# A change to a kernel

A Trainium2 kernel in Tile for eight cores. Each change is traced through the code before it is run; then its result is given, and at the end why.

## The inputs

From the reference program:

~~~python
kernel_name = 'mk_adaln_d1_jaxref_r4_254cea'
~~~

The reference program's inputs, by name, type and shape, before any split over the cores:

~~~text
L0_attn_x: bfloat16 [4, 2048, 256]
L0_attn_qkv_w: bfloat16 [256, 768]
L0_attn_qkv_b: bfloat16 [768]
L0_attn_out_w: bfloat16 [256, 256]
L0_attn_out_b: bfloat16 [256]
L0_ffn_gate_w: bfloat16 [16, 256]
L0_ffn_gate_bias: bfloat16 [16]
L0_ffn_w1: bfloat16 [16, 192, 256]
L0_ffn_w2: bfloat16 [16, 256, 192]
L0_ffn_w3: bfloat16 [16, 192, 256]
L0_ffn_ws1: bfloat16 [192, 256]
L0_ffn_ws2: bfloat16 [256, 192]
L0_ffn_ws3: bfloat16 [192, 256]
L0_c: bfloat16 [4, 256]
L0_wmod: bfloat16 [256, 1536]
~~~

## The kernel

This version passes the check below. Parts that the changes do not touch are left out, as marked.

~~~python
import numpy as np
import ml_dtypes
from concourse import mybir
import concourse.bass as bass
BF = mybir.dt.bfloat16
F16 = mybir.dt.float16
F32 = mybir.dt.float32
I32 = mybir.dt.int32
ACT = mybir.ActivationFunctionType
OP = mybir.AluOpType
AX = mybir.AxisListType
EN = mybir.EngineType
B, T, D = 4, 2048, 256
H, HD = 16, 16
E, I = 16, 192
NCH = 4
MT = 26
KROW = 1024.0
def input_shard_spec():
    ab = ("core_a", "core_b")
    return {"L0_attn_x": (ab, None, None), "L0_c": (ab, None)}
def _tables():
    bf = ml_dtypes.bfloat16
    inv = 1.0 / 10000.0 ** (np.arange(0, HD, 2, dtype=np.float32) / HD)
    fr = np.arange(T, dtype=np.float32)[:, None] * inv[None, :].astype(np.float32)
    rope = np.concatenate([np.sin(fr), np.cos(fr)], -1).astype(np.float32)
    S = rope[:, 0::2].T
    C = rope[:, 1::2].T
    C16 = np.concatenate([C, C], 0)
    S16 = np.concatenate([S, S], 0)
    tab = np.zeros((2, 128, 2, T), np.float32)
    big = 3.0e38
    mask = np.zeros((2, 128, 64), np.float32)
    for par in range(2):
        perm = np.concatenate(
            [np.concatenate([t * 128 + par * 64 + np.arange(64), t * 128 + (1 - par) * 64 + np.arange(64)]) for t in range(16)]
        )
        tab[par, :, 0] = np.tile(C16[:, perm], (8, 1))
        tab[par, :, 1] = np.tile(S16[:, perm], (8, 1))
        p = np.arange(64)
        mask[par, :64] = big * (p[:, None] <= p[None, :])
        mask[par, 64:] = big * par
    p = np.arange(128)
    cols = np.stack(
        [(p // 16) % 2 == 0, (p // 16) % 2 == 1, KROW * (p % 32 == 16), KROW * (p % 32 == 0)], 1
    ).astype(np.float32)
    misc = np.zeros((128, 136), np.float32)
    misc[:, :128] = np.eye(128)
    misc[:, 128:136] = (p[:, None] // 16) == np.arange(8)[None, :]
    return tab.astype(np.float16), mask.astype(bf), cols, misc.astype(bf), np.eye(128, dtype=np.float32)
def kernel(tc, ins, outs):
    nc = tc.nc
    out = outs[0]
    x = ins["L0_attn_x"]
    tab, mask, cols, misc, ident32 = _tables()
    tab_d = nc.inline_tensor(tab, name="ropetab")
    mask_d = nc.inline_tensor(mask, name="masktab")
    cols_d = nc.inline_tensor(cols, name="colstab")
    misc_d = nc.inline_tensor(misc, name="misctab")
    id32_d = nc.inline_tensor(ident32, name="ident32tab")
    idx16 = np.zeros((128, 2, 16), np.int32)
    idx16[:] = 15 - np.arange(16)[None, None, :]
    idx4 = np.zeros((128, 8), np.int32)
    idx4[:] = 3 - (np.arange(8) % 4)[None, :]
    idx_d = nc.inline_tensor(np.concatenate([idx16.reshape(128, 32), idx4], 1), name="idxtab")
    comb_d = [nc.dram_tensor(f"comb_dram{c}", [E, 256], BF) for c in range(NCH)]
    from contextlib import ExitStack
    with ExitStack() as st:
        const = st.enter_context(tc.sbuf_pool(name="const", bufs=1))
        wk = st.enter_context(tc.sbuf_pool(name="wk", bufs=2))
        pp = st.enter_context(tc.sbuf_pool(name="pp", bufs=2))
        rp = st.enter_context(tc.sbuf_pool(name="rp", bufs=8))
        ps_s = st.enter_context(tc.psum_pool(name="ps_s", bufs=1))
        ps_a = st.enter_context(tc.psum_pool(name="ps_a", bufs=1))
        ps_y = st.enter_context(tc.psum_pool(name="ps_y", bufs=1))
        ps_g = st.enter_context(tc.psum_pool(name="ps_g", bufs=1))
        flip = [0]
        def gu(shape, dt, name):
            flip[0] ^= 1
            return ps_g.tile(shape, dt, name=name, tag="AB"[flip[0]])
        def gu_fixed(shape, dt, name, tag):
            return ps_g.tile(shape, dt, name=name, tag=tag)
# ... lines 83 to 85 left out
        def raw(shape, name, dt=BF):
            return rp.tile(shape, dt, name=name, tag="raw")
        prologue = ExitStack()
        prologue.enter_context(tc.manual_schedule(engines={EN.PE, EN.DVE, EN.Pool, EN.Activation, EN.SP}))
        xt = [raw([128, 4, D], f"xt{c}") for c in range(NCH)]
        xv = x[:, :, :].rearrange("b (t two i) d -> (b two) i t d", two=2, i=64)
        c_col = const.tile([128, 2], BF, name="c_col")
        nc.scalar.dma_start(out=c_col[:], in_=ins["L0_c"][0, :].rearrange("(k p) -> p k", p=128))
        wqkv = [raw([128, 768], f"wqkv{k}") for k in range(2)]
        wmod = const.tile([128, 2, 1536], BF, name="wmod")
        wmv = ins["L0_wmod"][:, :].rearrange("(k p) n -> p k n", p=128)
        rtab = const.tile([128, 2, T], F16, name="rtab")
        tv = tab_d[:, :, :, :]
        nc.scalar.dma_start(out=wmod[:, :, 0:512], in_=wmv[:, :, 0:512])
        nc.sync.dma_start(out=xt[0][0:64], in_=xv[bass.ds(par, 1), :, 0:4, :])
        nc.sync.dma_start(out=xt[0][64:128], in_=xv[bass.ds(opar, 1), :, 0:4, :])
        for k in range(2):
            nc.scalar.dma_start(out=wqkv[k][:], in_=ins["L0_attn_qkv_w"][128 * k : 128 * k + 128, :])
        nc.sync.dma_start(out=rtab[:, :, 0:512], in_=tv[bass.ds(par, 1), :, :, 0:512])
        miscs = const.tile([128, 136], BF, name="miscs")
        nc.gpsimd.dma_start(out=miscs[:], in_=misc_d[:, :])
        identb = miscs[:, 0:128]
        brow = const.tile([1, 768], BF, name="brow")
        nc.gpsimd.dma_start(out=brow[:], in_=ins["L0_attn_qkv_b"][:].rearrange("(o n) -> o n", o=1))
        colc = const.tile([128, 4], F32, name="colc")
        nc.gpsimd.dma_start(out=colc[:], in_=cols_d[:, :])
        maskt = const.tile([128, 64], BF, name="maskt")
        xo = const.tile([128, 8, D], BF, name="xo")
        xo_v = x[:, :, :].rearrange("b (cq tt two i) d -> (b two) tt i cq d", two=2, i=64, tt=2)
        wo_raw = const.tile([128, 2, D], BF, name="wo_raw")
        obrow = const.tile([1, D], BF, name="obrow")
        gw_raw = const.tile([16, D], BF, name="gw_raw")
        gb16 = const.tile([128, E], BF, name="gb16")
        id32 = const.tile([128, 128], F32, name="id32")
        idxt = const.tile([128, 40], I32, name="idxt")
        def late_loads():
            for c in range(1, 2):
                nc.sync.dma_start(out=xt[c][0:64], in_=xv[bass.ds(par, 1), :, 4 * c : 4 * c + 4, :])
# ... lines 124 to 139 left out
        KE = const.tile([128, 2, T], F16, name="KE")
        KO = const.tile([128, 2, T], F16, name="KO")
        QE = const.tile([128, 2, 1024], F16, name="QE")
        QO = const.tile([128, 2, 1024], F16, name="QO")
        V = const.tile([128, 16, H, 17], BF, name="V")
        w1T = const.tile([128, 2, MT * 128], BF, name="w1T")
        w3T = const.tile([128, 2, MT * 128], BF, name="w3T")
        w2T = const.tile([128, MT, D], BF, name="w2T")
        ones1 = const.tile([1, 128], BF, name="ones1")
        nc.vector.memset(ones1[:], 1.0)
        warm = const.tile([128, 512], BF, name="warm")
        nc.vector.memset(warm[:], 0.0)
        id16 = const.tile([128, 128], F16, name="id16")
        ones16 = const.tile([1, 128], F16, name="ones16")
        nc.vector.memset(ones16[:], 1.0)
        mhalf = const.tile([128, 16], F32, name="mhalf")
        nc.gpsimd.memset(mhalf[:], -0.5)
        nc.gpsimd.memset(V[:, :, :, 16:17], 1.0)
        wps = ps_y.tile([128, 512], F32, name="wps", tag="y")
        for _ in range(12):
            nc.tensor.matmul(wps[:], lhsT=warm[:, 0:128], rhs=warm[:], start=True, stop=True)
        ctan = const.tile([128, 2], F32, name="ctan")
        nc.scalar.activation(ctan[:], c_col[:], ACT.Tanh, scale=0.5)
        csil = const.tile([128, 2], BF, name="csil")
        chalf = const.tile([128, 2], F32, name="chalf")
# ... lines 165 to 167 left out
        modc = const.tile([128, 12], F32, name="modc")
        opc = const.tile([128, 12], F32, name="opc")
        def mod_cols(j0, j1):
            mps = gu([128, j1 - j0], F32, "mps")
            for j in range(j0, j1):
                for k in range(2):
                    nc.tensor.matmul(mps[:, j - j0 : j - j0 + 1], lhsT=wmod[:, k, 128 * j : 128 * j + 128], rhs=csil[:, k : k + 1], start=(k == 0), stop=(k == 1))
            nc.vector.tensor_copy(out=modc[:, j0:j1], in_=mps[:])
            nc.vector.tensor_scalar(out=opc[:, j0:j1], in0=modc[:, j0:j1], scalar1=1.0, scalar2=None, op0=OP.add)
        mod_cols(0, 4)
        sab = const.tile([128, 2], BF, name="sab")
        nc.vector.tensor_copy(out=sab[:], in_=modc[:, 0:2])
        opn = const.tile([128, 2], F32, name="opn")
        nc.vector.tensor_scalar(out=opn[:], in0=opc[:, 2:4], scalar1=-1.0, scalar2=None, op0=OP.mult)
        Ws = const.tile([128, 2, 4, 256], F16, name="Ws")
        Wv = const.tile([128, 2, 256], F16, name="Wv")
        bcol = const.tile([128, 8], F32, name="bcol")
        bvb = const.tile([128, 2], F16, name="bvb")
        def perm_views(dst, src):
            d = dst.rearrange("p (qk ab) n -> p qk ab n", qk=2)
            sv = src.rearrange("p (h j two) -> p h two j", j=8, two=2)
            da = [d[:, qk, 0, :].rearrange("p (h two j) -> p h two j", two=2, j=8) for qk in range(2)]
            db = [d[:, qk, 1, :].rearrange("p (h two j) -> p h two j", two=2, j=8) for qk in range(2)]
            return sv, da, db
        def scale_w(k):
            sv, da, db = perm_views(Ws[:, k], wqkv[k][:, 0:512])
            sc, scn = opc[:, 2 + k : 3 + k], opn[:, k : k + 1]
            for qk in (1, 0):
                h = slice(16 * qk, 16 * qk + 16)
                if k == 0:
                    nc.vector.tensor_scalar(out=da[qk], in0=sv[:, h], scalar1=sc, scalar2=None, op0=OP.mult)
                    nc.vector.tensor_scalar(out=db[qk][:, :, 0, :], in0=sv[:, h, 1, :], scalar1=scn, scalar2=None, op0=OP.mult)
                    nc.vector.tensor_scalar(out=db[qk][:, :, 1, :], in0=sv[:, h, 0, :], scalar1=sc, scalar2=None, op0=OP.mult)
                else:
                    nc.scalar.mul(da[qk], sv[:, h], sc)
                    nc.scalar.mul(db[qk][:, :, 0, :], sv[:, h, 1, :], scn)
                    nc.scalar.mul(db[qk][:, :, 1, :], sv[:, h, 0, :], sc)
        def bias_rows():
            brs = const.tile([1, 4, 256], F16, name="brs")
            bvr = const.tile([1, 256], F16, name="bvr")
            for n0, n1 in ((0, 512), (512, 768)):
                br = gu([1, n1 - n0], F32, "br")
                for k in range(2):
                    nc.tensor.matmul(br[:], lhsT=sab[:, k : k + 1], rhs=wqkv[k][:, n0:n1], start=(k == 0), stop=False)
                nc.tensor.matmul(br[:], lhsT=ones1[:, 0:1], rhs=brow[:, n0:n1], start=False, stop=True)
                if n0 == 0:
                    sv, da, db = perm_views(brs[:], br[:])
                    for qk in range(2):
                        h = slice(16 * qk, 16 * qk + 16)
                        nc.scalar.copy(da[qk], sv[:, h])
                        nc.scalar.mul(db[qk][:, :, 0, :], sv[:, h, 1, :], -1.0)
                        nc.scalar.copy(db[qk][:, :, 1, :], sv[:, h, 0, :])
                else:
                    nc.scalar.copy(bvr[:], br[:])
            yield
            bps = gu([128, 10], F32, "bps")
            for j in range(10):
                src = brs[:, j // 2, 128 * (j % 2) : 128 * (j % 2) + 128] if j < 8 else bvr[:, 128 * (j - 8) : 128 * (j - 8) + 128]
                nc.tensor.matmul(bps[:, j : j + 1], lhsT=src, rhs=ones16[:, 0:1], start=True, stop=True)
            nc.vector.tensor_copy(out=bcol[:], in_=bps[:, 0:8])
            nc.vector.tensor_copy(out=bvb[:], in_=bps[:, 8:10])
        eps5 = 1e-5
        def proj(c):
# ... lines 231 to 233 left out
            xn = wk.tile([128, 4, D], F16, name="xn")
            mv = wk.tile([128, 4, 2], F32, name="mv")
            ve = wk.tile([128, 4], F32, name="ve")
            rs = wk.tile([128, 4], F32, name="rs")
            for hf in range(2):
                for t in range(2 * hf, 2 * hf + 2):
                    s6 = wk.tile([128, 6], F32, name="s6")
# ... lines 241 to 250 left out
            xnT = wk.tile([128, 2, 4, 128], F16, name="xnT")
# ... lines 252 to 262 left out
            def q_part(g):
# ... lines 264 to 267 left out
                ta = wk.tile([128, 2, 256], F16, name="ta_q")
# ... lines 269 to 272 left out
                qs = wk.tile([128, 256], F16, name="qs")
# ... lines 274 to 279 left out
            def k_part(g):
                ta = wk.tile([128, 2, 512], F16, name="ta_k")
# ... lines 282 to 287 left out
                ks = wk.tile([128, 512], F16, name="ks")
# ... lines 289 to 292 left out
                else:
                    eng.tensor_scalar(out=KO[:, g, cs], in0=ks[:], scalar1=colc[:, 1:2], scalar2=colc[:, 3:4], op0=OP.mult, op1=OP.add)
            def v_part(t2):
                vp = gu([128, 2, 256], F32, "vp")
                for t in range(2):
                    for k in range(2):
                        nc.tensor.matmul(vp[:, t], lhsT=xnT[:, k, 2 * t2 + t, :], rhs=Wv[:, k, :], start=(k == 0), stop=(k == 1))
                t0 = 4 * c + 2 * t2
                nc.vector.tensor_copy(out=V[:, t0 : t0 + 2, :, 0:16], in_=vp[:].rearrange("p t (h d) -> p t h d", h=H))
# ... lines 302 to 316 left out
        gab = const.tile([128, 2, D], F32, name="gab")
        Wo = const.tile([128, 2, D], F16, name="Wo")
        obg = const.tile([1, D], F16, name="obg")
        gwT = const.tile([128, 2, E], F32, name="gwT")
        wo16 = const.tile([128, 2, D], F16, name="wo16")
        csb = const.tile([128, 2, 128], BF, name="csb")
        def wprep_small():
            mod_cols(6, 10)
            nc.vector.tensor_copy(out=csb[:], in_=csil[:].unsqueeze(2).broadcast_to([128, 2, 128]))
            nc.gpsimd.tensor_copy(out=wo16[:], in_=wo_raw[:])
            yield
            gp = gu([128, 2, D], F32, "gp")
            for j, off in ((0, 512), (1, 1280)):
                for k in range(2):
                    nc.tensor.matmul(gp[:, j], lhsT=csb[:, k, :], rhs=wmod[:, k, off : off + 256], start=(k == 0), stop=(k == 1))
            sg = wk.tile([128, 2, D], F32, name="sg", tag="yg")
            ag = wk.tile([128, 2, D], F32, name="ag", tag="yg")
            nc.vector.tensor_scalar(out=sg[:], in0=gp[:], scalar1=0.0, scalar2=2.0, op0=OP.is_ge, op1=OP.mult)
            nc.vector.tensor_scalar(out=sg[:], in0=sg[:], scalar1=-1.0, scalar2=None, op0=OP.add)
            nc.vector.tensor_tensor(out=ag[:], in0=sg[:], in1=gp[:], op=OP.mult)
            nc.vector.scalar_tensor_tensor(out=gab[:], in0=ag[:], scalar=0.25, in1=sg[:], op0=OP.max, op1=OP.mult)
            nc.vector.tensor_tensor(out=Wo[:], in0=wo_raw[:], in1=gab[:, 0:1, :].broadcast_to([128, 2, D]), op=OP.mult)
            yield
            op = gu([1, D], F32, "op")
            for k in range(2):
                nc.tensor.matmul(op[:], lhsT=bvb[:, k : k + 1], rhs=wo16[:, k, :], start=(k == 0), stop=False)
            nc.tensor.matmul(op[:], lhsT=ones1[:, 0:1], rhs=obrow[:], start=False, stop=True)
            nc.vector.tensor_tensor(out=obg[:], in0=op[:], in1=gab[0:1, 0, :], op=OP.mult)
            gt = gu([128, 2, E], BF, "gt")
            for k in range(2):
                nc.tensor.transpose(gt[:, k, :], gw_raw[:, 128 * k : 128 * k + 128], miscs[0:16, 0:16])
            nc.vector.tensor_copy(out=gwT[:], in_=gt[:])
            yield
        groups = [(0, 6), (6, 6), (12, 6), (18, 6), (24, 2)]
        def load_rows(w, ws, m0, n, name):
            r = raw([128, 6, D], name)
            if m0 < 24:
                nc.gpsimd.dma_start(out=r[:], in_=ins[w][:, :, :].flatten_outer_dims()[128 * m0 : 128 * (m0 + n), :].rearrange("(m p) h -> p m h", p=128))
            else:
                nc.gpsimd.memset(r[64:128, 1, :], 0.0)
                nc.gpsimd.dma_start(out=r[:, 0, :], in_=ins[ws][0:128, :])
                nc.gpsimd.dma_start(out=r[0:64, 1, :], in_=ins[ws][128:192, :])
            return r
        def load_cols(m0, n, name):
            r = raw([128, 2, 768], name)
            if m0 < 24:
                e0 = m0 * 128 // I
                for k in range(2):
                    nc.gpsimd.dma_start(
                        out=r[:, k, :].rearrange("p (e i) -> p e i", i=I),
                        in_=ins["L0_ffn_w2"][e0 : e0 + 4, 128 * k : 128 * k + 128, :].rearrange("e p i -> p e i"))
            else:
                nc.gpsimd.memset(r[:, :, I:256], 0.0)
                for k in range(2):
                    nc.gpsimd.dma_start(out=r[:, k, 0:I], in_=ins["L0_ffn_ws2"][128 * k : 128 * k + 128, :])
            return r
        def wprep():
            for m0, n in groups:
                r1 = load_rows("L0_ffn_w1", "L0_ffn_ws1", m0, n, "r1")
                r3 = load_rows("L0_ffn_w3", "L0_ffn_ws3", m0, n, "r3")
                r2 = load_cols(m0, n, "r2")
                for h in range(0, n, 3):
                    hn = min(3, n - h)
                    for dst, r in ((w1T, r1), (w3T, r3)):
                        tp = gu([128, 2, 3, 128], BF, "tp")
                        for i in range(hn):
                            for k in range(2):
                                nc.tensor.transpose(tp[:, k, i, :], r[:, h + i, 128 * k : 128 * k + 128], identb)
                        o = dst[:, :, 128 * (m0 + h) : 128 * (m0 + h + hn)].rearrange("p k (i f) -> p k i f", i=hn)
                        if dst is w1T:
                            nc.vector.tensor_copy(out=o, in_=tp[:, :, 0:hn, :])
                        else:
                            nc.scalar.copy(o, tp[:, :, 0:hn, :])
                        yield
                    tp = gu([128, 3, 2, 128], BF, "tp")
                    for i in range(hn):
                        for k in range(2):
                            nc.tensor.transpose(tp[:, i, k, :], r2[:, k, 128 * (h + i) : 128 * (h + i) + 128], identb)
                    src = tp[:, 0:hn].rearrange("p i k f -> p i (k f)")
                    if m0 < 24:
                        nc.vector.tensor_copy(out=w2T[:, m0 + h : m0 + h + hn, :], in_=src)
                    else:
                        nc.vector.tensor_scalar(out=w2T[:, m0 + h : m0 + h + hn, :], in0=src, scalar1=0.5, scalar2=None, op0=OP.mult)
                    yield
        attn_t = {}
        def attn_units(c):
            units = []
            for g in range(2):
                for par_h, KX, QX in ((0, KE, QE), (1, KO, QO)):
                    hs = [(r, 2 * r + par_h) for r in range(4)]
                    first, last = par_h == 0, par_h == 1
                    for kt in range(0, 4 * c, 2):
                        units.append((g, KX, QX, hs, "full", kt, first and kt == 0, False))
                    units.append((g, KX, QX, hs, "d02", 4 * c, first and c == 0, False))
                    units.append((g, KX, QX, hs, "d13", 4 * c, False, last))
            return units
        def emit_S(c, u):
            g, KX, QX, hs, kind, kt, _, _ = u
            s = ps_s.tile([128, 4, 512], F32, name="st", tag="st")
            q0 = 256 * c
            if kind == "full":
                segs = [(kt, 0, 0, 256), (kt + 1, 256, 0, 256)]
            elif kind == "d02":
                segs = [(kt, 0, 0, 256), (kt + 2, 256, 128, 128)]
            else:
                segs = [(kt + 1, 0, 64, 192), (kt + 3, 192, 192, 64)]
            for k, o, q, n in segs:
                for i, (r, _) in enumerate(hs):
                    nc.tensor.matmul(
                        s[:, i, o : o + n], lhsT=KX[32 * r : 32 * r + 32, g, 128 * k : 128 * k + 128],
                        rhs=QX[32 * r : 32 * r + 32, g, q0 + q : q0 + q + n], start=True, stop=True, skip_group_check=True)
            return s
        def emit_exp(c, u, s):
            kind = u[4]
            p = pp.tile([128, 4, 512], BF, name="pt", tag="pt")
            if kind == "full":
                nc.scalar.activation(p[:], s[:], ACT.Exp, scale=0.25)
                return p
            if kind == "d02":
                nc.scalar.activation(p[:, :, 0:384], s[:, :, 0:384], ACT.Exp, scale=0.25)
                m = p[:, :, 0:384].rearrange("p h (a b) -> p h a b", a=3)[:, :, 0:3:2, 0:64]
            else:
                z = p[:, :, 0:512].rearrange("p h (a b) -> p h a b", a=2)
                nc.gpsimd.memset(z[:, :, :, 0:64], 0.0)
                nc.scalar.activation(p[:, :, 64:256], s[:, :, 0:192], ACT.Exp, scale=0.25)
                nc.scalar.activation(p[:, :, 320:384], s[:, :, 192:256], ACT.Exp, scale=0.25)
                m = z[:, :, :, 64:128]
            nc.vector.tensor_tensor(out=m, in0=m, in1=maskt[:].unsqueeze(1).unsqueeze(1).broadcast_to([128, 4, 2, 64]), op=OP.min)
            return p
        acc_t = {}
        def emit_AV(c, u, p):
            g, KX, QX, hs, kind, kt, first, last = u
            if first:
                acc_t[0] = ps_a.tile([128, 2, 8, 17], F32, name="acc", tag="acc")
            acc = acc_t[0]
            if kind == "full":
                ops = [(kt + j, qb, 256 * j + 128 * qb) for j in range(2) for qb in range(2)]
            elif kind == "d02":
                ops = [(kt, 0, 0), (kt, 1, 128), (kt + 2, 1, 256)]
            else:
                ops = [(kt + 1, 0, 0), (kt + 1, 1, 128), (kt + 3, 1, 256)]
            nops = len(ops) * 4
            n = 0
            for i, (_, hh) in enumerate(hs):
                for t, qb, o in ops:
                    nc.tensor.matmul(
                        acc[:, qb, hh, :], lhsT=p[:, i, o : o + 128], rhs=V[:, t, 8 * g + hh, :],
                        start=(first and n == 0), stop=(last and n == nops - 1), skip_group_check=True)
                    n += 1
            if last:
                if g == 0:
                    attn_t[c] = wk.tile([128, 2, D], F16, name="attn")
                rec = wk.tile([128, 2, 8], F32, name="rec")
                nc.vector.reciprocal(out=rec[:], in_=acc[:, :, :, 16])
                nc.vector.tensor_tensor(
                    out=attn_t[c][:, :, 128 * g : 128 * g + 128].rearrange("p q (h d) -> p q h d", h=8), in0=acc[:, :, :, 0:16],
                    in1=rec[:].unsqueeze(3).broadcast_to([128, 2, 8, 16]), op=OP.mult)
        x1_t, h2T_t, cb_t = {}, {}, {}
        mt = lambda name, shape=[128, 32], dt=F32: wk.tile(shape, dt, name=name)
        def post(c):
            at = attn_t[c]
            aT = wk.tile([128, 2, 2, 128], F16, name="aT")
            tp = gu([128, 2, 2, 128], F16, "tp")
            for k in range(2):
                for qb in range(2):
# ... lines 482 to 489 left out
            x1 = wk.tile([128, 2, D], F32, name="x1", bufs=3)
# ... lines 491 to 497 left out
            ve = mt("ve2", [128, 2])
            nc.vector.tensor_scalar(out=ve[:], in0=mv[:, :, 1], scalar1=eps5, scalar2=None, op0=OP.add)
            rs = mt("rs2", [128, 2])
            nc.gpsimd.tensor_tensor(out=rs[:], in0=ve[:], in1=mhalf[:, 0:2], op=OP.pow)
            yield
            yield
            h2 = wk.tile([128, 2, D], F32, name="h2", bufs=1)
            for qb in range(2):
                nc.vector.tensor_scalar(out=h2[:, qb, :], in0=x1[:, qb, :], scalar1=mv[:, qb, 0:1], scalar2=rs[:, qb : qb + 1], op0=OP.subtract, op1=OP.mult)
            yield
            tf = gu([128, 2, 2, 128], F32, "tf")
            for k in range(2):
                for qb in range(2):
                    nc.tensor.transpose(tf[:, k, qb, :], h2[:, qb, 128 * k : 128 * k + 128], id32[:])
            h2f = wk.tile([128, 2, 256], F32, name="h2f", bufs=1)
            h2T = wk.tile([128, 2, 256], BF, name="h2T", bufs=3)
            h2T_t[c] = h2T
            for k in range(2):
                nc.vector.tensor_scalar(
                    out=h2f[:, k, :], in0=tf[:, k].rearrange("p a b -> p (a b)"), scalar1=opc[:, 8 + k : 9 + k], scalar2=modc[:, 6 + k : 7 + k], op0=OP.mult, op1=OP.add)
            nc.vector.tensor_copy(out=h2T[:], in_=h2f[:])
            yield
            yield
            lg = gu([128, 2, E], F32, "lg")
            for qb in range(2):
                for k in range(2):
                    nc.tensor.matmul(lg[:, qb], lhsT=h2f[:, k, 128 * qb : 128 * qb + 128], rhs=gwT[:, k, :], start=(k == 0), stop=(k == 1))
            th = mt("th", [128, 2, E])
            nc.scalar.activation(th[:], lg[:], ACT.Tanh, scale=0.5)
            yield
            v = nc.vector
# ... lines 529 to 531 left out
            v.tensor_tensor(out=sb[:].rearrange("p (q a) b -> p q (a b)", q=2), in0=sc[:], in1=gb16[:].unsqueeze(1).broadcast_to([128, 2, E]), op=OP.add)
            def keyed(src, n, bits, code, name):
                k1 = mt(name + "k1", [128, n], I32)
                v.tensor_scalar(out=k1[:], in0=src.bitcast(I32), scalar1=31, scalar2=bits, op0=OP.arith_shift_right, op1=OP.bitwise_and)
                v.tensor_tensor(out=k1[:], in0=k1[:], in1=code, op=OP.bitwise_xor)
                k2 = mt(name + "k2", [128, n], I32)
                v.tensor_scalar(out=k2[:], in0=src.bitcast(I32), scalar1=-1 - bits, scalar2=None, op0=OP.bitwise_and)
                k3 = mt(name + "k3", [128, n], I32)
                v.tensor_tensor(out=k3[:], in0=k2[:], in1=k1[:], op=OP.bitwise_or)
                return k3[:].bitcast(F32)
# ... lines 542 to 576 left out
            sl = mt("sl", [128, 2, E])
            v.tensor_tensor(out=sl[:], in0=mmq, in1=m8[:, :, 3:4].broadcast_to([128, 2, E]), op=OP.is_ge)
            v.tensor_tensor(out=sl[:], in0=sl[:], in1=sc[:], op=OP.mult)
            ws = mt("wsum", [128, 2])
            v.tensor_reduce(out=ws[:], in_=sl[:], axis=AX.X, op=OP.add)
            v.tensor_scalar(out=ws[:], in0=ws[:], scalar1=1e-20, scalar2=None, op0=OP.add)
            wr = mt("wr", [128, 2])
            v.reciprocal(out=wr[:], in_=ws[:])
            yield
            cm = wk.tile([128, 2, E], BF, name="cm")
            for qb in range(2):
                v.tensor_scalar(out=cm[:, qb, :], in0=sl[:, qb, :], scalar1=wr[:, qb : qb + 1], scalar2=1.25, op0=OP.mult, op1=OP.mult)
            yield
            yield
            ct = gu([16, 2, 128], BF, "ct")
            for qb in range(2):
                nc.tensor.transpose(ct[:, qb, :], cm[:, qb, :], identb)
            cT = wk.tile([16, 256], BF, name="cT")
            nc.vector.tensor_copy(out=cT[:].rearrange("p (q f) -> p q f", q=2), in_=ct[:])
            nc.sync.dma_start(out=comb_d[c][:, :], in_=cT[:])
            cv = comb_d[c][:, :].rearrange("(j two) (o f) -> two o j f", two=2, o=1)
            cb_t[c] = []
            for j0 in range(0, 8, 2):
                cb = raw([128, 6, 256], "cb")
                cb_t[c].append(cb)
                cbv = cb[:].rearrange("p (j m) f -> p m j f", m=3)
                js = slice(j0, j0 + 2)
                nc.sync.dma_start(out=cbv[:, 0], in_=cv[0][:, js].broadcast_to([128, 2, 256]))
                nc.sync.dma_start(out=cbv[0:64, 1], in_=cv[0][:, js].broadcast_to([64, 2, 256]))
                nc.sync.dma_start(out=cbv[64:128, 1], in_=cv[1][:, js].broadcast_to([64, 2, 256]))
                nc.sync.dma_start(out=cbv[:, 2], in_=cv[1][:, js].broadcast_to([128, 2, 256]))
            yield
        qorder = [12] + list(range(12))
        def moe(c, tail=False):
            h2T = h2T_t[c]
            y = None
            H3 = {}
            NQ = MT // 2
            LAG = 2
            for n in range(NQ + LAG):
                if n >= LAG:
                    m = 2 * qorder[n - LAG]
                    if y is None:
                        y = ps_y.tile([128, 2, D], F32, name="y", tag="y")
                    h3 = H3.pop(n - LAG)
                    for i in range(2):
                        for qb in range(2):
                            nc.tensor.matmul(y[:, qb], lhsT=h3[:, i, 128 * qb : 128 * qb + 128], rhs=w2T[:, m + i, :],
                                             start=(n == LAG and i == 0 and qb == 0), stop=(n == NQ + LAG - 1 and i == 1 and qb == 1), skip_group_check=True)
                if n < NQ:
                    m = 2 * qorder[n]
                    if tail and n % 3:
                        if n == 1:
                            big = ps_s.tile([128, 4, 512], F32, name="gq", tag="st")
                        j = 2 * (n % 3 - 1)
                        A, Bk = big[:, j].rearrange("p (i f) -> p i f", i=2), big[:, j + 1].rearrange("p (i f) -> p i f", i=2)
                    else:
                        A = gu_fixed([128, 2, 256], F32, "ga", "A")
                        Bk = gu_fixed([128, 2, 256], F32, "ub", "B")
                    for b, w in ((A, w1T), (Bk, w3T)):
                        for i in range(2):
                            for k in range(2):
                                nc.tensor.matmul(b[:, i], lhsT=w[:, k, 128 * (m + i) : 128 * (m + i) + 128], rhs=h2T[:, k, :], start=(k == 0), stop=(k == 1))
                    t = wk.tile([128, 2, 256], F32, name="tm", bufs=2)
                    nc.scalar.activation(t[:], A[:], ACT.Tanh, scale=0.5)
                    a = wk.tile([128, 2, 256], BF, name="am", bufs=2)
                    nc.vector.scalar_tensor_tensor(out=a[:], in0=t[:], scalar=1.0, in1=A[:], op0=OP.add, op1=OP.mult)
                    h3 = wk.tile([128, 2, 256], BF, name="hc", bufs=3)
                    if m < 24:
                        hh = wk.tile([128, 2, 256], BF, name="hm", bufs=2)
                        nc.vector.tensor_tensor(out=hh[:], in0=a[:], in1=Bk[:], op=OP.mult)
                        nc.gpsimd.tensor_tensor(out=h3[:], in0=hh[:], in1=cb_t[c][m // 6][:, m % 6 : m % 6 + 2, :], op=OP.mult)
                    else:
                        nc.vector.tensor_tensor(out=h3[:], in0=a[:], in1=Bk[:], op=OP.mult)
                    H3[n] = h3
                yield
            yg = wk.tile([128, 2, D], F32, name="yg")
            nc.vector.tensor_tensor(out=yg[:], in0=y[:], in1=gab[:, 1:2, :].broadcast_to([128, 2, D]), op=OP.mult)
            mine = wk.tile([128, 2, D], BF, name="mine", bufs=2)
            nc.vector.tensor_tensor(out=mine[:], in0=yg[:], in1=x1_t[c][:], op=OP.add)
            every = wk.tile([128, 8, 2, D], BF, name="every", bufs=1)
            with tc.collective(replica_groups=[list(range(8))], shared_outs=[every[:]], sems=1) as cc:
                inc = cc.remote_dma_broadcast_einops(every[:], mine[:], remote_sem=cc.sems[0], repeat="R p q f -> S p R q f")
                cc.wait_inc(cc.sems[0], inc, acquire=[every[:]])
            ov = out[:, :, :].rearrange("b (cq tt two i) d -> two tt i b cq d", two=2, i=64, tt=2)
            ev = every[:].rearrange("p (b two) q d -> p two b q d", two=2)
            for tt in range(2):
                for pr in range(2):
                    eng = nc.sync if not tail or pr == 0 else nc.scalar
                    for q in range(2):
                        eng.dma_start(out=ov[pr, tt, :, :, 2 * c + q, :], in_=ev[64 * tt : 64 * tt + 64, pr, :, q, :])
            yield
        def drain(gens):
            for g in gens:
                for _ in g:
                    pass
        def chain(gens):
            for g in gens:
                yield from g
        class Stream:
            def __init__(self, gens, start, end, steps):
                self.g, self.start, self.end, self.steps, self.done = chain(gens), start, end, steps, 0
            def run(self, i):
                if i < self.start:
                    return
                if self.end >= 10**9:
                    want = self.rate * (i + 1 - self.start)
                else:
                    want = self.steps if i + 1 >= self.end else self.steps * (i + 1 - self.start) / (self.end - self.start)
                while self.done < want:
                    self.done += 1
                    next(self.g, None)
                if i + 1 >= self.end:
                    for _ in self.g:
                        pass
# ... lines 692 to 694 left out
        br = bias_rows()
# ... lines 696 to 707 left out
        base = []
        for c in range(NCH):
            base.append(len(units))
            units += [(c,) + u for u in attn_units(c)]
        n = len(units)
        NP, NM = 10, MT // 2 + 3
        streams = [
            Stream([p0], 0, 3, 5),
            Stream([proj(1), wprep_small()], 1, base[1] - 1, NP + 4),
            Stream([proj(2)], base[1] - 1, base[1] + 12, NP),
            Stream([wprep()], base[1] - 1, base[2] + 4, 25),
            Stream([post(0)], base[1] + 1, base[2] - 1, 12),
            Stream([proj(3)], base[2], base[2] + 16, NP),
            Stream([post(1)], base[2] + 1, base[2] + 14, 12),
            Stream([moe(0)], base[2] + 5, base[3] + 1, NM),
            Stream([post(2)], base[3] + 1, base[3] + 14, 12),
            Stream([chain([moe(1)])], base[3] + 1, base[3] + 17, NM),
        ]
        m2 = moe(2)
        m2s = Stream([m2], base[3] + 17, n, NM - 5)
        m2s.end = 10**9
        m2s.rate = (NM - 5) / (n - base[3] - 17)
        with tc.manual_schedule(engines={mybir.EngineType.PE}):
            S = emit_S(0, units[0][1:])
            for i in range(n):
                c, u = units[i][0], units[i][1:]
                P = emit_exp(c, u, S)
                for st_ in streams + [m2s]:
                    st_.run(i)
                if i + 1 < n:
                    S = emit_S(units[i + 1][0], units[i + 1][1:])
                emit_AV(c, u, P)
            p3 = post(3)
            while True:
                a = next(p3, 1)
                b = next(m2, 1)
                if a == 1 and b == 1:
                    break
            drain([moe(3, True)])
~~~

## The check

Each version is built for the chip and then run in the instruction-level simulator with its race detector on. The run must end, and the outputs must be finite and agree with the reference within bounds. A version can fail by a data race, a semaphore race, a deadlock, NaN or inf, wrong values, a read of memory that it has not written, or a refusal by the build. The simulator fills memory that was never written with NaN and refuses most reads of bytes that still belong to an earlier tile. Tile gives a tile its slot at its first write; tiles of one tag take their slots in the order in which the code first writes them, while other ready work may be reordered; a deadlock over slots is found when the kernel is built.

## Change 1, to the kernel above

~~~diff
--- before.py
+++ after.py
@@ -47,12 +47,18 @@
     misc = np.zeros((128, 136), np.float32)
     misc[:, :128] = np.eye(128)
     misc[:, 128:136] = (p[:, None] // 16) == np.arange(8)[None, :]
-    return tab.astype(np.float16), mask.astype(bf), cols, misc.astype(bf), np.eye(128, dtype=np.float32)
+    sel = np.zeros((16, 24, 128), np.float32)
+    for m in range(24):
+        for half in range(2):
+            e = (128 * m + 64 * half) // I
+            sel[e, m, 64 * half : 64 * half + 64] = 1.0
+    return sel.astype(bf), tab.astype(np.float16), mask.astype(bf), cols, misc.astype(bf), np.eye(128, dtype=np.float32)
 def kernel(tc, ins, outs):
     nc = tc.nc
     out = outs[0]
     x = ins["L0_attn_x"]
-    tab, mask, cols, misc, ident32 = _tables()
+    sel, tab, mask, cols, misc, ident32 = _tables()
+    sel_d = nc.inline_tensor(sel, name="seltab")
     tab_d = nc.inline_tensor(tab, name="ropetab")
     mask_d = nc.inline_tensor(mask, name="masktab")
     cols_d = nc.inline_tensor(cols, name="colstab")
@@ -105,7 +111,7 @@
         miscs = const.tile([128, 136], BF, name="miscs")
         nc.gpsimd.dma_start(out=miscs[:], in_=misc_d[:, :])
         identb = miscs[:, 0:128]
-        brow = const.tile([1, 768], BF, name="brow")
+        brow = raw([1, 768], "brow")
         nc.gpsimd.dma_start(out=brow[:], in_=ins["L0_attn_qkv_b"][:].rearrange("(o n) -> o n", o=1))
         colc = const.tile([128, 4], F32, name="colc")
         nc.gpsimd.dma_start(out=colc[:], in_=cols_d[:, :])
@@ -203,22 +209,22 @@
                     nc.scalar.mul(db[qk][:, :, 0, :], sv[:, h, 1, :], scn)
                     nc.scalar.mul(db[qk][:, :, 1, :], sv[:, h, 0, :], sc)
         def bias_rows():
-            brs = const.tile([1, 4, 256], F16, name="brs")
-            bvr = const.tile([1, 256], F16, name="bvr")
+            br5 = raw([1, 5, 256], "br5", F16)
+            brs, bvr = br5[:, 0:4, :], br5[:, 4, :]
             for n0, n1 in ((0, 512), (512, 768)):
                 br = gu([1, n1 - n0], F32, "br")
                 for k in range(2):
                     nc.tensor.matmul(br[:], lhsT=sab[:, k : k + 1], rhs=wqkv[k][:, n0:n1], start=(k == 0), stop=False)
                 nc.tensor.matmul(br[:], lhsT=ones1[:, 0:1], rhs=brow[:, n0:n1], start=False, stop=True)
                 if n0 == 0:
-                    sv, da, db = perm_views(brs[:], br[:])
+                    sv, da, db = perm_views(brs, br[:])
                     for qk in range(2):
                         h = slice(16 * qk, 16 * qk + 16)
                         nc.scalar.copy(da[qk], sv[:, h])
                         nc.scalar.mul(db[qk][:, :, 0, :], sv[:, h, 1, :], -1.0)
                         nc.scalar.copy(db[qk][:, :, 1, :], sv[:, h, 0, :])
                 else:
-                    nc.scalar.copy(bvr[:], br[:])
+                    nc.scalar.copy(bvr, br[:])
             yield
             bps = gu([128, 10], F32, "bps")
             for j in range(10):
@@ -329,8 +335,8 @@
             for j, off in ((0, 512), (1, 1280)):
                 for k in range(2):
                     nc.tensor.matmul(gp[:, j], lhsT=csb[:, k, :], rhs=wmod[:, k, off : off + 256], start=(k == 0), stop=(k == 1))
-            sg = wk.tile([128, 2, D], F32, name="sg", tag="yg")
-            ag = wk.tile([128, 2, D], F32, name="ag", tag="yg")
+            sg = wk.tile([128, 2, D], F32, name="sg", tag="h2", bufs=1)
+            ag = wk.tile([128, 2, D], F32, name="ag", tag="h2f", bufs=1)
             nc.vector.tensor_scalar(out=sg[:], in0=gp[:], scalar1=0.0, scalar2=2.0, op0=OP.is_ge, op1=OP.mult)
             nc.vector.tensor_scalar(out=sg[:], in0=sg[:], scalar1=-1.0, scalar2=None, op0=OP.add)
             nc.vector.tensor_tensor(out=ag[:], in0=sg[:], in1=gp[:], op=OP.mult)
@@ -371,10 +377,14 @@
                     nc.gpsimd.dma_start(out=r[:, k, 0:I], in_=ins["L0_ffn_ws2"][128 * k : 128 * k + 128, :])
             return r
         def wprep():
-            for m0, n in groups:
-                r1 = load_rows("L0_ffn_w1", "L0_ffn_ws1", m0, n, "r1")
-                r3 = load_rows("L0_ffn_w3", "L0_ffn_ws3", m0, n, "r3")
-                r2 = load_cols(m0, n, "r2")
+            def load(m0, n):
+                return (load_rows("L0_ffn_w1", "L0_ffn_ws1", m0, n, "r1"), load_rows("L0_ffn_w3", "L0_ffn_ws3", m0, n, "r3"), load_cols(m0, n, "r2"))
+            nxt = load(*groups[0])
+            yield
+            for gi, (m0, n) in enumerate(groups):
+                r1, r3, r2 = nxt
+                if gi + 1 < len(groups):
+                    nxt = load(*groups[gi + 1])
                 for h in range(0, n, 3):
                     hn = min(3, n - h)
                     for dst, r in ((w1T, r1), (w3T, r3)):
@@ -394,9 +404,9 @@
                             nc.tensor.transpose(tp[:, i, k, :], r2[:, k, 128 * (h + i) : 128 * (h + i) + 128], identb)
                     src = tp[:, 0:hn].rearrange("p i k f -> p i (k f)")
                     if m0 < 24:
-                        nc.vector.tensor_copy(out=w2T[:, m0 + h : m0 + h + hn, :], in_=src)
+                        nc.vector.tensor_tensor(out=w2T[:, m0 + h : m0 + h + hn, :], in0=src, in1=gab[:, 1:2, :].broadcast_to([128, hn, D]), op=OP.mult)
                     else:
-                        nc.vector.tensor_scalar(out=w2T[:, m0 + h : m0 + h + hn, :], in0=src, scalar1=0.5, scalar2=None, op0=OP.mult)
+                        nc.vector.scalar_tensor_tensor(out=w2T[:, m0 + h : m0 + h + hn, :], in0=src, scalar=0.5, in1=gab[:, 1:2, :].broadcast_to([128, hn, D]), op0=OP.mult, op1=OP.mult)
                     yield
         attn_t = {}
         def attn_units(c):
@@ -441,8 +451,13 @@
                 nc.scalar.activation(p[:, :, 64:256], s[:, :, 0:192], ACT.Exp, scale=0.25)
                 nc.scalar.activation(p[:, :, 320:384], s[:, :, 192:256], ACT.Exp, scale=0.25)
                 m = z[:, :, :, 64:128]
-            nc.vector.tensor_tensor(out=m, in0=m, in1=maskt[:].unsqueeze(1).unsqueeze(1).broadcast_to([128, 4, 2, 64]), op=OP.min)
+            masks.append(m)
             return p
+        masks = []
+        def emit_mask():
+            while masks:
+                m = masks.pop()
+                nc.vector.tensor_tensor(out=m, in0=m, in1=maskt[:].unsqueeze(1).unsqueeze(1).broadcast_to([128, 4, 2, 64]), op=OP.min)
         acc_t = {}
         def emit_AV(c, u, p):
             g, KX, QX, hs, kind, kt, first, last = u
@@ -471,7 +486,7 @@
                 nc.vector.tensor_tensor(
                     out=attn_t[c][:, :, 128 * g : 128 * g + 128].rearrange("p q (h d) -> p q h d", h=8), in0=acc[:, :, :, 0:16],
                     in1=rec[:].unsqueeze(3).broadcast_to([128, 2, 8, 16]), op=OP.mult)
-        x1_t, h2T_t, cb_t = {}, {}, {}
+        x1_t, h2T_t, cb_t, cT_t = {}, {}, {}, {}
         mt = lambda name, shape=[128, 32], dt=F32: wk.tile(shape, dt, name=name)
         def post(c):
             at = attn_t[c]
@@ -500,7 +515,6 @@
             rs = mt("rs2", [128, 2])
             nc.gpsimd.tensor_tensor(out=rs[:], in0=ve[:], in1=mhalf[:, 0:2], op=OP.pow)
             yield
-            yield
             h2 = wk.tile([128, 2, D], F32, name="h2", bufs=1)
             for qb in range(2):
                 nc.vector.tensor_scalar(out=h2[:, qb, :], in0=x1[:, qb, :], scalar1=mv[:, qb, 0:1], scalar2=rs[:, qb : qb + 1], op0=OP.subtract, op1=OP.mult)
@@ -516,7 +530,6 @@
                 nc.vector.tensor_scalar(
                     out=h2f[:, k, :], in0=tf[:, k].rearrange("p a b -> p (a b)"), scalar1=opc[:, 8 + k : 9 + k], scalar2=modc[:, 6 + k : 7 + k], op0=OP.mult, op1=OP.add)
             nc.vector.tensor_copy(out=h2T[:], in_=h2f[:])
-            yield
             yield
             lg = gu([128, 2, E], F32, "lg")
             for qb in range(2):
@@ -582,38 +595,52 @@
             v.tensor_scalar(out=ws[:], in0=ws[:], scalar1=1e-20, scalar2=None, op0=OP.add)
             wr = mt("wr", [128, 2])
             v.reciprocal(out=wr[:], in_=ws[:])
-            yield
             cm = wk.tile([128, 2, E], BF, name="cm")
             for qb in range(2):
                 v.tensor_scalar(out=cm[:, qb, :], in0=sl[:, qb, :], scalar1=wr[:, qb : qb + 1], scalar2=1.25, op0=OP.mult, op1=OP.mult)
-            yield
             yield
             ct = gu([16, 2, 128], BF, "ct")
             for qb in range(2):
                 nc.tensor.transpose(ct[:, qb, :], cm[:, qb, :], identb)
             cT = wk.tile([16, 256], BF, name="cT")
             nc.vector.tensor_copy(out=cT[:].rearrange("p (q f) -> p q f", q=2), in_=ct[:])
-            nc.sync.dma_start(out=comb_d[c][:, :], in_=cT[:])
-            cv = comb_d[c][:, :].rearrange("(j two) (o f) -> two o j f", two=2, o=1)
-            cb_t[c] = []
-            for j0 in range(0, 8, 2):
-                cb = raw([128, 6, 256], "cb")
-                cb_t[c].append(cb)
-                cbv = cb[:].rearrange("p (j m) f -> p m j f", m=3)
-                js = slice(j0, j0 + 2)
-                nc.sync.dma_start(out=cbv[:, 0], in_=cv[0][:, js].broadcast_to([128, 2, 256]))
-                nc.sync.dma_start(out=cbv[0:64, 1], in_=cv[0][:, js].broadcast_to([64, 2, 256]))
-                nc.sync.dma_start(out=cbv[64:128, 1], in_=cv[1][:, js].broadcast_to([64, 2, 256]))
-                nc.sync.dma_start(out=cbv[:, 2], in_=cv[1][:, js].broadcast_to([128, 2, 256]))
+            cT_t[c] = cT
+            if c < NCH - 1:
+                nc.sync.dma_start(out=comb_d[c][:, :], in_=cT[:])
+                cv = comb_d[c][:, :].rearrange("(j two) (o f) -> two o j f", two=2, o=1)
+                cb_t[c] = []
+                for j0 in range(0, 8, 2):
+                    cb = raw([128, 6, 256], "cb")
+                    cb_t[c].append(cb)
+                    cbv = cb[:].rearrange("p (j m) f -> p m j f", m=3)
+                    js = slice(j0, j0 + 2)
+                    nc.sync.dma_start(out=cbv[:, 0], in_=cv[0][:, js].broadcast_to([128, 2, 256]))
+                    nc.sync.dma_start(out=cbv[0:64, 1], in_=cv[0][:, js].broadcast_to([64, 2, 256]))
+                    nc.sync.dma_start(out=cbv[64:128, 1], in_=cv[1][:, js].broadcast_to([64, 2, 256]))
+                    nc.sync.dma_start(out=cbv[:, 2], in_=cv[1][:, js].broadcast_to([128, 2, 256]))
             yield
         qorder = [12] + list(range(12))
+        pend = []
+        def flush():
+            while pend:
+                pend.pop(0)()
         def moe(c, tail=False):
             h2T = h2T_t[c]
             y = None
-            H3 = {}
+            HM, H3, CB = {}, {}, {}
             NQ = MT // 2
-            LAG = 2
+            LAG = 4 if tail else 2
+            if tail:
+                big = ps_s.tile([128, 4, 512], F32, name="gq", tag="st")
             for n in range(NQ + LAG):
+                flush()
+                k = n - (2 if tail else 1)
+                if k in HM:
+                    m = 2 * qorder[k]
+                    h3 = wk.tile([128, 2, 256], BF, name="hc", bufs=3)
+                    H3[k] = h3
+                    cbs = CB.pop(k)[:] if tail else cb_t[c][m // 6][:, m % 6 : m % 6 + 2, :]
+                    nc.gpsimd.tensor_tensor(out=h3[:], in0=HM.pop(k)[:], in1=cbs, op=OP.mult)
                 if n >= LAG:
                     m = 2 * qorder[n - LAG]
                     if y is None:
@@ -625,35 +652,38 @@
                                              start=(n == LAG and i == 0 and qb == 0), stop=(n == NQ + LAG - 1 and i == 1 and qb == 1), skip_group_check=True)
                 if n < NQ:
                     m = 2 * qorder[n]
-                    if tail and n % 3:
-                        if n == 1:
-                            big = ps_s.tile([128, 4, 512], F32, name="gq", tag="st")
-                        j = 2 * (n % 3 - 1)
+                    if tail:
+                        j = 2 * (n % 2)
                         A, Bk = big[:, j].rearrange("p (i f) -> p i f", i=2), big[:, j + 1].rearrange("p (i f) -> p i f", i=2)
                     else:
-                        A = gu_fixed([128, 2, 256], F32, "ga", "A")
-                        Bk = gu_fixed([128, 2, 256], F32, "ub", "B")
+                        A = gu_fixed([128, 2, 256], F32, "ga", "A")[:]
+                        Bk = gu_fixed([128, 2, 256], F32, "ub", "B")[:]
                     for b, w in ((A, w1T), (Bk, w3T)):
                         for i in range(2):
                             for k in range(2):
                                 nc.tensor.matmul(b[:, i], lhsT=w[:, k, 128 * (m + i) : 128 * (m + i) + 128], rhs=h2T[:, k, :], start=(k == 0), stop=(k == 1))
                     t = wk.tile([128, 2, 256], F32, name="tm", bufs=2)
-                    nc.scalar.activation(t[:], A[:], ACT.Tanh, scale=0.5)
-                    a = wk.tile([128, 2, 256], BF, name="am", bufs=2)
-                    nc.vector.scalar_tensor_tensor(out=a[:], in0=t[:], scalar=1.0, in1=A[:], op0=OP.add, op1=OP.mult)
-                    h3 = wk.tile([128, 2, 256], BF, name="hc", bufs=3)
-                    if m < 24:
-                        hh = wk.tile([128, 2, 256], BF, name="hm", bufs=2)
-                        nc.vector.tensor_tensor(out=hh[:], in0=a[:], in1=Bk[:], op=OP.mult)
-                        nc.gpsimd.tensor_tensor(out=h3[:], in0=hh[:], in1=cb_t[c][m // 6][:, m % 6 : m % 6 + 2, :], op=OP.mult)
-                    else:
-                        nc.vector.tensor_tensor(out=h3[:], in0=a[:], in1=Bk[:], op=OP.mult)
-                    H3[n] = h3
+                    nc.scalar.activation(t[:], A, ACT.Tanh, scale=0.5)
+                    def finish(n=n, m=m, A=A, Bk=Bk, t=t):
+                        a = wk.tile([128, 2, 256], BF, name="am", bufs=2)
+                        nc.vector.scalar_tensor_tensor(out=a[:], in0=t[:], scalar=1.0, in1=A, op0=OP.add, op1=OP.mult)
+                        if m < 24:
+                            hh = HM[n] = wk.tile([128, 2, 256], BF, name="hm", bufs=3)
+                        else:
+                            hh = H3[n] = wk.tile([128, 2, 256], BF, name="hc", bufs=3)
+                        nc.vector.tensor_tensor(out=hh[:], in0=a[:], in1=Bk, op=OP.mult)
+                    pend.append(finish)
+                if tail and n >= 2 and n - 1 < NQ:
+                    k = n - 1
+                    m = 2 * qorder[k]
+                    cp = gu([128, 2, 256], F32, "cp")
+                    for i in range(2):
+                        nc.tensor.matmul(cp[:, i], lhsT=selt[(m + i) // 12][:, (m + i) % 12, :], rhs=cT_t[c][:], start=True, stop=True)
+                    CB[k] = wk.tile([128, 2, 256], BF, name="cbt", bufs=2)
+                    nc.scalar.copy(CB[k][:], cp[:])
                 yield
-            yg = wk.tile([128, 2, D], F32, name="yg")
-            nc.vector.tensor_tensor(out=yg[:], in0=y[:], in1=gab[:, 1:2, :].broadcast_to([128, 2, D]), op=OP.mult)
             mine = wk.tile([128, 2, D], BF, name="mine", bufs=2)
-            nc.vector.tensor_tensor(out=mine[:], in0=yg[:], in1=x1_t[c][:], op=OP.add)
+            nc.vector.tensor_tensor(out=mine[:], in0=y[:], in1=x1_t[c][:], op=OP.add)
             every = wk.tile([128, 8, 2, D], BF, name="every", bufs=1)
             with tc.collective(replica_groups=[list(range(8))], shared_outs=[every[:]], sems=1) as cc:
                 inc = cc.remote_dma_broadcast_einops(every[:], mine[:], remote_sem=cc.sems[0], repeat="R p q f -> S p R q f")
@@ -714,33 +744,50 @@
         streams = [
             Stream([p0], 0, 3, 5),
             Stream([proj(1), wprep_small()], 1, base[1] - 1, NP + 4),
-            Stream([proj(2)], base[1] - 1, base[1] + 12, NP),
-            Stream([wprep()], base[1] - 1, base[2] + 4, 25),
-            Stream([post(0)], base[1] + 1, base[2] - 1, 12),
-            Stream([proj(3)], base[2], base[2] + 16, NP),
-            Stream([post(1)], base[2] + 1, base[2] + 14, 12),
+            Stream([proj(2)], base[1] - 1, base[1] + 14, NP),
+            Stream([wprep()], base[1] - 3, base[2] + 4, 26),
+            Stream([post(0)], base[1] + 2, base[2] - 2, 9),
+            Stream([proj(3)], base[2], base[2] + 18, NP),
+            Stream([post(1)], base[2] + 2, base[2] + 16, 9),
+            Stream([post(2)], base[3] + 2, base[3] + 16, 9),
             Stream([moe(0)], base[2] + 5, base[3] + 1, NM),
-            Stream([post(2)], base[3] + 1, base[3] + 14, 12),
-            Stream([chain([moe(1)])], base[3] + 1, base[3] + 17, NM),
+            Stream([moe(1)], base[3] + 1, base[3] + 17, NM),
         ]
         m2 = moe(2)
         m2s = Stream([m2], base[3] + 17, n, NM - 5)
         m2s.end = 10**9
         m2s.rate = (NM - 5) / (n - base[3] - 17)
-        with tc.manual_schedule(engines={mybir.EngineType.PE}):
+        with tc.manual_schedule(engines={EN.PE, EN.DVE, EN.Activation}):
             S = emit_S(0, units[0][1:])
             for i in range(n):
                 c, u = units[i][0], units[i][1:]
                 P = emit_exp(c, u, S)
+                flush()
                 for st_ in streams + [m2s]:
                     st_.run(i)
+                emit_mask()
                 if i + 1 < n:
                     S = emit_S(units[i + 1][0], units[i + 1][1:])
                 emit_AV(c, u, P)
+            selt = [raw([16, 12, 128], f"sel{k}") for k in range(2)]
+            for k in range(2):
+                nc.sync.dma_start(out=selt[k][:], in_=sel_d[:, 12 * k : 12 * k + 12, :])
             p3 = post(3)
-            while True:
-                a = next(p3, 1)
-                b = next(m2, 1)
-                if a == 1 and b == 1:
-                    break
-            drain([moe(3, True)])
+            for _ in range(4):
+                flush()
+                next(p3)
+                next(m2, None)
+            m3 = moe(3, True)
+            flush()
+            next(p3)
+            next(m2, None)
+            next(m3)
+            flush()
+            next(p3)
+            drain([m2])
+            next(p3)
+            next(m3)
+            flush()
+            next(p3)
+            drain([p3])
+            drain([m3])
~~~

### Trace

1. Hunks in order.
- `_tables` returns a new `sel` [16,24,128] in bf16; `sel_d` is inlined.
- `brow` moves from `const` to the `raw` tag (8 slots). `brs` and `bvr` become views of one raw tile, `br5`.
- `sg` and `ag` move from tag `yg` to tags `h2` and `h2f`, bufs=1.
- `wprep` loads one group ahead, has one extra yield, and folds `gab[:,1]` into `w2T`.
- The mask op is deferred through `masks` to `emit_mask`.
- `post` loses four yields, and its comb DMAs are skipped for c=3.
- `moe` defers the DVE half through `pend`, adds `HM` and `CB`, and in the tail keeps A and B in `big`, uses LAG 4 and makes `cp` by matmul.
- `yg` goes; `mine` reads `y` directly.
- Streams are re-timed. PE, DVE and ACT are now all manual, and the tail is interleaved by hand.

2. `sel`. Row 128m+64·half belongs to expert row//192. As 192 = 3·64, each half has one expert; m=23 gives 3008//192 = 15. In `cp[:, i] = selt^T @ cT`, lhsT is [16,128], rhs is [16,256] and the output is [128,256], so column f receives that expert's weight. `(m+i)//12` stays in 0..1 for m ≤ 22. The `start=True` of i=1 clears bits of the bank and not data, as the Trainium skill's PSUM page states, so half 0 survives. Closed.

3. Raw slots in the prologue. The printed tiles are xt0..3, wqkv0..1, brow and br5: eight for eight slots. The largest raw tile is still 6·256·2 = 3072 bytes, and br5 needs 2560. Lines 124 to 139 and 696 to 707 are left out, so other raw tiles there and the exact time bias_rows ends cannot be seen.

4. Raw slots in the loop. `attn_units` gives 8, 16, 24 and 32 units, so base = 0, 8, 24, 48 and n = 80. `wprep` runs from i=5 to 28 at 26/23 steps per unit. At i=5 it wants 1.13, so two steps run: groups 0 and 1 are loaded, six tiles. xt2 and xt3 remain, total eight. Stream 2 wants 14·5/6 = 11.7 by then, so twelve steps of proj(1) and its successor have been issued first. This fits provided the earlier six tiles have had their readers.

5. Does a later load wait on something that waits on it? Group 2 loads at step 8, after group 0's last transposes at step 7. post(0) reaches its cb tiles near i=19 to 20, when wprep has done 17 to 19 steps. In the earlier case xt3, g2 and g3 hold seven slots; cb0 takes the eighth and cb1..3 await g2's transposes, steps 17 to 19. Group 4, step 20, then finds xt3, four cb and g3, and awaits g3's release at steps 23 to 25. Those transposes need neither cb nor group 4, and `Stream([moe(0)], base[2] + 5, ...)`, which uses cb, starts at i=29, after wprep drains at i=27.

6. Could the waiting Pool load block the Pool memset in `emit_exp`, which PE needs? Pool and SP are absent from `engines={EN.PE, EN.DVE, EN.Activation}`, so other ready Pool work may go ahead of a load without a slot. Closed by that line. Later, cb(1) at about i=38 uses cb(0)'s four plus four freed; cb(2), from i=50 on, finds moe(0) finished at i=48. `selt` comes after moe(1) ended at i=64, with only cb(2) left.

7. Is `gab` written before `w2T` reads it? The third `wprep` compute step is step 4. Wants are 1.13, 2.26 and 3.39 at i=5, 6, 7, so it runs at i=7. Stream 2 has end 7 and drains `wprep_small` at i=6. So `gab` comes first. `gab` rows are equal across partitions because `csb` is a broadcast, so scaling column d of `w2T` equals scaling `y`. The 0.5 is kept. One operand is PSUM, the other SBUF: legal on DVE. `mine` likewise has one PSUM input.

8. `sg`/`ag` are 2048 bytes as `h2`/`h2f`; their last readers are issued by i=6, and post(0) starts at i=10. Space: +2048 for `cbt`, +1024 for `hm`, −4096 for `yg`, −4096 for the const rows. No growth.

9. Mask. `emit_AV` reads p after `emit_mask`, which is issued in the same trip; `masks` holds at most one entry and is defined before the first call. Closed.

10. Do pending finishes hold banks A/B while another stream asks through `gu` on in-order engines? moe sits after every proj, post and wprep in `streams`, moe(0) ends before moe(1) starts at 49, and moe(1) ends at i=64 before m2s at 65. The next trip calls `flush()` before the streams, and each moe trip also flushes first. Thus every A/B reader is issued before the next writer. Whether a left-out line of post or proj keeps a `gu` tile over a yield cannot be seen.

11. Non-tail pipeline. n=0 (m=24): finish puts H3[0]. n=2: flush makes HM[1], k=1 makes H3[1], y pops 0. n=7: H3[6] made, y pops 5. n=13: H3[12] made, pops 11. n=14 pops 12. At most two hc live of three.

12. Tail pipeline. At n, H3[n-2] is made from HM[n-2] and CB[n-2]; CB[n-2] was written at n-1. n=3 uses CB[1] from n=2; n=14 uses CB[12] from n=13; n=16 pops 12. hc live: n-4, n-3, n-2 = three. cbt: CB[n-3] is consumed at trip n-1, before CB[n-1] is written at n. hm: two live of three. Banks of `big` alternate 0–1 and 2–3, and finish(n-2) precedes their reuse.

13. Tail interleave. m2s issues 11 steps in i=65..79 (0.733·15), leaving 5 of 16: four in the loop, then one for the output. A float excess would make it one fewer, which `next(m2, None)` tolerates. m3's first trip follows the fifth `next(p3)` and reads `h2T_t[3]`. Its hc[0] is live beside m2's at most two, within three. m3's `y` is first written at n=4, after m2's `mine`.

14. Bare `next(p3)` runs eight times. Printed yields now number six: rs, h2, h2T, th, cm, end. Two must lie in left-out lines, with two at most before rs for `h2T` to be ready. The earlier pacing of 12 against ten printed yields fits this, but it is not proved. `cT_t[3]` exists once p3 is drained, before m3's n=2.

15. Weighing. No fault follows from the printed lines. The riskiest new access is the read of `gab` in `wprep`, closed by the end `base[1] - 1` of stream 2. The next is the raw tag at exactly eight tiles, closed by proj(1) being issued first and by Pool and SP being free to reorder. If something fails, a slot deadlock is the likeliest. The forecast is a pass.

Verdict before the run: it passes the check (chance of passing: 80 in 100).

### Result

The version passed the check.

## Why change 1 passed

A near version deadlocked:

~~~text
concourse.bass_interp.DeadlockException: Deadlock detected!
Tile tf_1890 (needed by I-1891, InstMatmult from kernel.py::525) is waiting for a slot of tag 'B' of pool 'ps_g' (bufs=1); all of that tag's slots are held by ub_1855.
If the tiles on a line above must be live at the same time, raise bufs= for their tag or give some of them another tag.
Core 0, ins I-1892, InstMatmult from kernel.py::525 deadlocked waiting for instruction I-1891, InstMatmult from kernel.py::525 to start in instruction I-1892
Core 0, ins I-1893, InstMatmult from kernel.py::525 deadlocked waiting for instruction I-1892, InstMatmult from kernel.py::525 to start in instruction I-1893
[cut]
~~~

From that version to this one (the hunks that bear on the fault; one other is left out):

~~~diff
--- before.py
+++ after.py
@@ -621,8 +621,12 @@
             yield
         qorder = [12] + list(range(12))
+        pend = []
+        def flush():
+            while pend:
+                pend.pop(0)()
         def moe(c, tail=False):
             h2T = h2T_t[c]
             y = None
-            G, HM, H3, CB = {}, {}, {}, {}
+            HM, H3, CB = {}, {}, {}
             NQ = MT // 2
             LAG = 4 if tail else 2
@@ -630,16 +634,5 @@
                 big = ps_s.tile([128, 4, 512], F32, name="gq", tag="st")
             for n in range(NQ + LAG):
-                if 1 <= n <= NQ:
-                    A, Bk, t = G.pop(n - 1)
-                    m = 2 * qorder[n - 1]
-                    a = wk.tile([128, 2, 256], BF, name="am", bufs=2)
-                    nc.vector.scalar_tensor_tensor(out=a[:], in0=t[:], scalar=1.0, in1=A, op0=OP.add, op1=OP.mult)
-                    if m < 24:
-                        hh = wk.tile([128, 2, 256], BF, name="hm", bufs=3)
-                        HM[n - 1] = hh
-                    else:
-                        hh = wk.tile([128, 2, 256], BF, name="hc", bufs=3)
-                        H3[n - 1] = hh
-                    nc.vector.tensor_tensor(out=hh[:], in0=a[:], in1=Bk, op=OP.mult)
+                flush()
                 k = n - (2 if tail else 1)
                 if k in HM:
@@ -672,5 +665,13 @@
                     t = wk.tile([128, 2, 256], F32, name="tm", bufs=2)
                     nc.scalar.activation(t[:], A, ACT.Tanh, scale=0.5)
-                    G[n] = (A, Bk, t)
+                    def finish(n=n, m=m, A=A, Bk=Bk, t=t):
+                        a = wk.tile([128, 2, 256], BF, name="am", bufs=2)
+                        nc.vector.scalar_tensor_tensor(out=a[:], in0=t[:], scalar=1.0, in1=A, op0=OP.add, op1=OP.mult)
+                        if m < 24:
+                            hh = HM[n] = wk.tile([128, 2, 256], BF, name="hm", bufs=3)
+                        else:
+                            hh = H3[n] = wk.tile([128, 2, 256], BF, name="hc", bufs=3)
+                        nc.vector.tensor_tensor(out=hh[:], in0=a[:], in1=Bk, op=OP.mult)
+                    pend.append(finish)
                 if tail and n >= 2 and n - 1 < NQ:
                     k = n - 1
@@ -762,4 +763,5 @@
                 c, u = units[i][0], units[i][1:]
                 P = emit_exp(c, u, S)
+                flush()
                 for st_ in streams + [m2s]:
                     st_.run(i)
@@ -773,14 +775,18 @@
             p3 = post(3)
             for _ in range(4):
+                flush()
                 next(p3)
                 next(m2, None)
             m3 = moe(3, True)
+            flush()
             next(p3)
             next(m2, None)
             next(m3)
+            flush()
             next(p3)
             drain([m2])
             next(p3)
             next(m3)
+            flush()
             next(p3)
             drain([p3])
~~~

The easiest break is a bank-holding tile whose last reader is issued too late. PE, DVE and ACT issue in program order under `manual_schedule`. `moe` takes `ga`/`ub` on tags A and B (one slot each) and defers their DVE readers, while `post` takes A and B through `gu`.

In the near version those readers sat in `moe`'s next trip. `post`, which runs earlier in the stream list, could then issue its `tf` transposes and the DVE ops reading `tf` first. Those DVE ops wait for `tf`, `tf` waits for the slot of `ub`, and `ub` waits for its `op=OP.mult` reader, which stands behind them on DVE. The message names the slot part of this: `tf_1890` waits for tag 'B', held by `ub_1855`; the order on DVE is read from the code. The pair is likely `post(1)` beside `moe(0)`, whose streams overlap; the message gives no index.

Now `finish` goes into `pend`, and `flush()` stands before `st_.run(i)`, at the head of each `moe` trip, and before the `next(p3)` calls in the tail that follow a pending finish. The readers of A and B are thus issued before another printed tile asks for the tag. The rule, that a slot's last reader must precede in issue order any op on the same in-order engine that waits on the next holder, follows from the code and the message. Only the simulator was run; the chip was not run.

The trace in hindsight. The forecast was right. Step 10 decided it: it asks whether pending finishes hold A/B and closes on the call of `flush()` before the streams, which is what the near version lacked. It covers the main loop only; step 13 walks the tail without citing the `flush()` calls before `next(p3)`. Step 15 names `gab` as the riskiest access, where the near run puts the risk on tag B.

The recounted numbers hold: wprep steps 2 to 7 for group 0, 11 m2 steps in the loop, three live `hc` tiles in the tail. Steps 3, 10 and 14 rest partly on left-out lines. The pass settles the raw slot count, that `post` has at least two unseen yields, and whether a hidden line holds a `gu` tile too long.

To carry over. When a reader of a one-slot PSUM tile is deferred on an engine in manual order, check that it is issued before any other generator takes that tag and queues work on the same engine. Check this in the loop and in the hand-written tail alike.
